# A change to a kernel

A Trainium2 kernel in raw Bass. Each change is traced through the code before it is run; then its result is given, and at the end why.

## The inputs

From the reference program:

~~~python
kernel_name = 'mk_seq_postln_d1_jaxref_r8_b89e8e'
~~~

The reference program's inputs, by name, type and shape:

~~~text
L0_attn_x: float32 [2, 1024, 128]
L0_attn_W_Iq: float32 [128, 128]
L0_attn_W_Ik: float32 [128, 128]
L0_attn_W_Iw: float32 [128, 4]
L0_attn_gate_bias: float32 [4]
L0_attn_head_bias: float32 [16]
L0_attn_W_q: float32 [128, 128]
L0_attn_W_k: float32 [128, 128]
L0_attn_W_v: float32 [128, 128]
L0_attn_W_gv: float32 [128, 128]
L0_attn_W_go: float32 [128, 128]
L0_attn_W_o: float32 [128, 128]
L0_attn_variance_ema: float32 []
L0_ffn_router_w: float32 [128, 14]
L0_ffn_w1: float32 [14, 128, 256]
L0_ffn_b1: float32 [14, 256]
L0_ffn_w2: float32 [14, 256, 128]
L0_ffn_b2: float32 [14, 128]
~~~

## The kernel

This version passes the check below. Parts that the changes do not touch are left out, as marked.

~~~python
import math
from contextlib import ExitStack, contextmanager
import numpy as np
import concourse.bass as bass
from concourse import mybir
ALU = mybir.AluOpType
ACT = mybir.ActivationFunctionType
AX = mybir.AxisListType
F32 = mybir.dt.float32
BF16 = mybir.dt.bfloat16
U32 = mybir.dt.uint32
FP8 = mybir.dt.float8e4
B, T, C = 2, 1024, 128
H, HD = 16, 8
IH, DI = 4, 32
HG = H // IH
# ... lines 17 to 19 left out
P = 128
TILES = T // P
N = B * TILES
# ... lines 23 to 33 left out
V_RING, SIDE_RING, TIE_RING, SOFT_RING = 4, 4, 3, 3
# ... lines 35 to 39 left out
def schedule(rounds):
# ... lines 41 to 52 left out
    for slot in range(heads + 4 * HG + H):
        u, r = divmod(slot, HG)
        t, at = divmod(slot, H)
# ... lines 56 to 100 left out
def build(nc, a, out):
    ctx = ExitStack()
    spots_dram = nc.dram_tensor("spots", (BLOCKS * P, ROW), F32).ap()
    with ctx:
        def sb(name, shape, dt=F32):
            return ctx.enter_context(nc.sbuf_tensor(name, shape, dt))
        def pb(name, shape, dt=F32):
            return ctx.enter_context(nc.psum_tensor(name, shape, dt))
        def sem(name):
            return ctx.enter_context(nc.semaphore(name))
        ident = sb("ident", [P, P])
# ... lines 112 to 114 left out
        w_rot = sb("w_rot", [P, 4 * P])
# ... lines 116 to 127 left out
        turned = sb("turned", [P, 2, 2 * P])
# ... lines 129 to 135 left out
        k_rows = sb("k_rows", [P, H, T], BF16)
# ... lines 137 to 139 left out
        left = sb("left", [P, T])
        scored = sb("scored", [P, V_RING, T])
# ... lines 142 to 149 left out
        soft_probs = sb("soft_probs", [P, SOFT_RING, T])
        turned_probs = sb("turned_probs", [P, 2, HG, T])
        indexer_gate = sb("indexer_gate", [P, N, IH])
        head_gate = sb("head_gate", [P, H])
        minus_gate = sb("minus_gate", [P, H])
# ... lines 155 to 178 left out
        x1 = rows[:, :, 0:C]
        earlier = sb("earlier", [P, P], BF16)
# ... lines 181 to 185 left out
        GROUP = 4
# ... lines 187 to 199 left out
        def carve(*shape):
            at, size = carved[0], math.prod(shape)
# ... lines 202 to 204 left out
        def carve_soft(*shape):
            at, size = carved_soft[0], math.prod(shape)
            carved_soft[0] += size
            part = soft[:, 1, at:at + size]
# ... lines 209 to 212 left out
        best, first, route_sum, slot = carve_soft(N), carve_soft(N), carve_soft(N), carve_soft(N)
        slot_id = carve_soft(N).bitcast(U32)
        blocks_of, blocks_to, base = carve_soft(E), carve_soft(E), carve_soft(E)
        expert_of, expert_int = carve_soft(BLOCKS), carve_soft(BLOCKS).bitcast(mybir.dt.int32)
        passed = carve_soft(BLOCKS, E)
# ... lines 218 to 244 stand in the diff
        p_turn = pb("p_turn", [P, T])
# ... lines 246 to 252 stand in the diff
        w1_loaded = [sem(f"w1_loaded{r}") for r in range(W_RING)]
        w2_loaded, b2_loaded = sem("w2_loaded"), sem("b2_loaded")
        route_const, spots_cleared = sem("route_const"), sem("spots_cleared")
        fx_made, fx_copied = sem("fx_made"), sem("fx_copied")
        router_made, route_step, route_exp, rank_made = (
            sem("router_made"), sem("route_step"), sem("route_exp"), sem("rank_made"))
        weights_made, slots_made, experts_made = sem("weights_made"), sem("slots_made"), sem("experts_made")
        scattered = sem("scattered")
        spots_loaded = [sem(f"spots_loaded{k}") for k in range(len(LOADS))]
# ... lines 262 to 270 stand in the diff
            tt(t2, xs[1], ys[2], ALU.mult, back=2)
            tt(e_, t1, p_, ALU.subtract, back=2)
            tt(t3, xs[2], ys[1], ALU.mult, back=2)
            tt(e_, e_, t2, ALU.add, back=2)
            tt(t1, xs[2], ys[2], ALU.mult, back=2)
            tt(e_, e_, t3, ALU.add, back=2)
            tt(e_, e_, t1, ALU.add)
        @contextmanager
        def where_needed(eng, general):
            if general:
# ... lines 281 to 284 left out
        def attention(general):
            tag = "_general" if general else ""
            ROUNDS = (K_MAX if general else K_MIN) // 8
            x_loaded = sem("x_loaded" + tag)
            xT_made, xT_copied = sem("xT_made" + tag), sem("xT_copied" + tag)
            rot_made, rot_used, rot_parts = sem("rot_made" + tag), sem("rot_used" + tag), sem("rot_parts" + tag)
            idx_made, idx_copied = sem("idx_made" + tag), sem("idx_copied" + tag)
            gates_made, gates_tanh, gates_ready, values_made = (
                sem("gates_made" + tag), sem("gates_tanh" + tag), sem("gates_ready" + tag), sem("values_made" + tag))
            rope_loaded = [sem(f"rope_loaded{r}" + tag) for r in range(2)]
            stacked = [sem(f"stacked{r}" + tag) for r in range(2)]
            STACK = 16 * 2 * len(PAIRS)
            means_made, spread_made = sem("means_made" + tag), sem("spread_made" + tag)
            clamped, keys_step, keys_scored = sem("clamped" + tag), sem("keys_step" + tag), sem("keys_scored" + tag)
            logits_made, logits_copied, exp_made, keys_made, tanh_made = (
                sem("logits_made" + tag), sem("logits_copied" + tag), sem("exp_made" + tag), sem("keys_made" + tag), sem("tanh_made" + tag))
            top_step, kept = sem("top_step" + tag), sem("kept" + tag)
            edge_step, sides_made = sem("edge_step" + tag), sem("sides_made" + tag)
            ties_marked, counted = sem("ties_marked" + tag), sem("counted" + tag)
# ... lines 304 to 306 left out
            scores_made, softened = sem("scores_made" + tag), sem("softened" + tag)
            probs_made, probs_turned, probs_ready = (
                sem("probs_made" + tag), sem("probs_turned" + tag), sem("probs_ready" + tag))
            values_done = sem("values_done" + tag)
            out_copied, out_upright = sem("out_copied" + tag), sem("out_upright" + tag)
            att_used, att_gated, att_turned, att_copied, mixed = (
                sem("att_used" + tag), sem("att_gated" + tag), sem("att_turned" + tag), sem("att_copied" + tag), sem("mixed" + tag))
            norm_step, norm_stats, norm_root, norm_done = (
                sem("norm_step" + tag), sem("norm_stats" + tag), sem("norm_root" + tag), sem("norm_done" + tag))
            def head_of(n, g, hh):
                return H * n + HG * g + hh
            def wide(m):
                return m // H % TILES >= 4
            def bank_of(m):
                return 0 if wide(m) else 512 * (m % 2)
            def bank_free(m):
                return m if wide(m) or m and wide(m - 1) else m - 1
# ... lines 324 to 330 stand in the diff
                    i = n % TILES
                    if n >= 2:
                        sp.wait_ge(rot_used, 2 * (n - 1))
                    sp.dma_start(rope[:, n % 2, :, :], a["rope"][:, i, :, :]).then_inc(rope_loaded[n % 2], 16)
                def stack(n):
                    b, i = divmod(n, TILES)
                    sp.wait_ge(rot_parts, 6 * (n + 1))
                    if b:
                        sp.wait_ge(scores_made, H * TILES)
                    if n >= Q_RING:
                        sp.wait_ge(scores_made, H * (n - Q_RING + 1))
                    for row, (qp, kp) in enumerate(PAIRS):
                        rows = slice(HD * row, HD * (row + 1))
                        sp.dma_start(q_stack[rows, n % Q_RING, :, :],
                                     parts[:, n % 2, qp, 0:P]).then_inc(stacked[n % 2], 16)
# ... lines 346 to 356 stand in the diff
                                          (expert_id[:], "expert_id"), (variance_ema[:], "variance_ema"),
                                          (rank[:], "rank")):
                            sp.dma_start(dst, a[name]).then_inc(loaded, 16)
                        sp.wait_ge(route_const, 2)
                        sp.dma_start(spots_dram.rearrange("(b p) c -> p b c", p=P),
                                     blank[:, :].unsqueeze(1).to_broadcast([P, BLOCKS, ROW])).then_inc(spots_cleared, 16)
# ... lines 363 to 370 left out
            def _(pe):
# ... lines 372 to 376 left out
                def project(n):
                    take_misc(xT_copied, n + 1)
                    if n == 0:
                        pe.wait_ge(x_loaded, 16)
                    nc.tensor.transpose(p_misc[:, 0:P], x1[:, n, :], ident[:]).then_inc(xT_made, 1)
                def rotate(n):
                    take_misc(rot_used, 2 * (n + 1))
                    for m in range(4):
                        last = nc.tensor.matmul(p_misc[:, m * P:(m + 1) * P], w_rot[:, m * P:(m + 1) * P],
                                                xT[:, n % 2, :], start=True, stop=True)
                    last.then_inc(rot_made, 1)
                def index(n):
                    take_misc(idx_copied, 2 * (n + 1))
                    for m in range(2):
                        last = nc.tensor.matmul(p_misc[:, m * P:(m + 1) * P], w_idx[:, m * P:(m + 1) * P],
                                                xT[:, n % 2, :], start=True, stop=True)
                    last.then_inc(idx_made, 1)
# ... lines 394 to 411 left out
                def scores(n, g, hh):
# ... lines 413 to 421 left out
                    for c in range(0, length, 512):
                        d = min(512, length - c)
                        at = bank_of(m) + c
# ... lines 425 to 430 left out
                def turn_probs(n, g, hh):
# ... lines 432 to 435 left out
                    for j in range(n % TILES + 1):
                        at = bank_of(m) + j * P
# ... lines 438 to 461 left out
                def upright(n):
                    take_misc(att_used, 2 * (n + 1))
                    pe.wait_ge(out_copied, n + 1)
                    for g in range(IH):
                        last = nc.tensor.transpose(p_misc[:, g * P:(g + 1) * P], out_turned[:, g, :], ident[:, :])
                    last.then_inc(out_upright, 1)
                def turn(n):
                    take_misc(att_copied, n + 1)
                    pe.wait_ge(att_gated, n + 1)
                    nc.tensor.transpose(p_misc[:, 0:P], attg[:, :], ident[:, :]).then_inc(att_turned, 1)
# ... lines 472 to 477 stand in the diff
                       "scores": scores, "turn_probs": turn_probs, "values": weigh_values,
                       "upright": upright, "turn": turn, "mix": mix}
                with where_needed(pe, general):
# ... lines 481 to 486 stand in the diff
                    act.wait_ge(xT_made, n + 1)
                    nc.scalar.copy(xT[:, n % 2, :], p_misc[:, 0:P]).then_inc(xT_copied, 1)
                def index(n):
                    b, i = divmod(n, TILES)
                    act.wait_ge(idx_made, n + 1)
                    nc.scalar.copy(q_idx[:, n % 2, :], p_misc[:, 0:P]).then_inc(idx_copied, 1)
                    nc.scalar.copy(k_idx[:, b, i * P:(i + 1) * P], p_misc[:, P:2 * P]).then_inc(idx_copied, 1)
                def gate_tanh(n):
# ... lines 495 to 497 left out
                    nc.scalar.activation(gates[:, n % 4, :], p_misc[:, P:GW], ACT.Tanh, scale=0.5).then_inc(gates_tanh, 1)
# ... lines 499 to 537 left out
                def tie(n, g, hh):
# ... lines 539 to 543 left out
                    nc.scalar.activation(ties[:, m % TIE_RING, 1:length + 1], side[:, m % SIDE_RING, 0:length],
                                         ACT.Tanh, scale=-32.0, bias=tie_bias[:, 0:1]).then_inc(ties_marked, 1)
                def probabilities(n, g, hh):
# ... lines 547 to 549 left out
                    p_ = soft_probs[:, m % SOFT_RING, 0:length]
                    nc.scalar.activation(p_, p_, ACT.Exp, scale=-1.0,
                                         bias=neg_max[:, m % (2 * HG):m % (2 * HG) + 1]).then_inc(probs_made, 1)
                def copy_probs(n, g, hh):
# ... lines 554 to 559 left out
                    at = bank_of(m)
                    nc.scalar.copy(turned_probs[:, u % 2, hh, 0:length], p_turn[:, at:at + length]).then_inc(probs_ready, 1)
# ... lines 562 to 564 left out
                        act.wait_ge(out_upright, n)
                    nc.scalar.copy(out_turned[:, :, :], p_val[:, :].rearrange("p (g t) -> p g t", g=IH)).then_inc(out_copied, 1)
# ... lines 567 to 572 stand in the diff
                       "gather": upright, "turn_copy": turn}
                with where_needed(act, general):
                    for step, *w in steps:
                        if step in run:
                            run[step](*w)
            @block.gpsimd
            def _(pool):
                def rotate(n):
                    pool.wait_ge(rot_used, 2 * (n + 1))
                    if n >= 2:
                        pool.wait_ge(stacked[n % 2], STACK * (n // 2))
                    base = 6 * n
                    nc.gpsimd.tensor_tensor(rotated[:, :], turned[:, 0, :], turned[:, 1, :], ALU.add).then_inc(rot_parts, 1)
                    pool.wait_ge(rot_parts, base + 1)
                    nc.gpsimd.tensor_copy(parts[:, n % 2, 0, :], rotated[:, :]).then_inc(rot_parts, 1)
                    pool.wait_ge(rot_parts, base + 2)
                    nc.gpsimd.tensor_tensor(rest[:, :], rotated[:, :], parts[:, n % 2, 0, :], ALU.subtract).then_inc(rot_parts, 1)
                    pool.wait_ge(rot_parts, base + 3)
                    nc.gpsimd.tensor_copy(parts[:, n % 2, 1, :], rest[:, :]).then_inc(rot_parts, 1)
                    pool.wait_ge(rot_parts, base + 4)
                    nc.gpsimd.tensor_tensor(rest[:, :], rest[:, :], parts[:, n % 2, 1, :], ALU.subtract).then_inc(rot_parts, 1)
                    pool.wait_ge(rot_parts, base + 5)
                    nc.gpsimd.tensor_copy(parts[:, n % 2, 2, :], rest[:, :]).then_inc(rot_parts, 1)
# ... lines 596 to 628 left out
                def find_spread(n):
                    if general:
                        return
# ... lines 632 to 638 stand in the diff
                        ins.then_inc(limits_step, 1)
                        count[0] += 1
                        pool.wait_ge(limits_step, count[0])
                    if n == 0:
                        count[0] = 0
# ... lines 644 to 646 left out
                        link(nc.gpsimd.tensor_tensor(head_share[:, :], head_gate[:, :], head_gate[:, :], ALU.mult))
                        link(nc.gpsimd.tensor_scalar(head_share[:, :], head_share[:, :], spread[:, 1, 0:1],
                                                     K_BASE / (4.0 * T), op0=ALU.mult, op1=ALU.mult))
# ... lines 650 to 652 left out
                    link(nc.gpsimd.tensor_scalar(s0, s0, float(T - length), 0.0, op0=ALU.mult, op1=ALU.add))
# ... lines 654 to 656 left out
                    link(nc.gpsimd.tensor_tensor(
                        limits[:, H * n:H * (n + 1)].rearrange("p (g h) -> p g h", g=IH),
                        head_share[:, :].rearrange("p (g h) -> p g h", g=IH),
                        s2.unsqueeze(2).to_broadcast([P, IH, HG]), ALU.mult))
                def score_keys(n, g, hh):
# ... lines 662 to 668 stand in the diff
                        pool.wait_ge(sides_made, m - V_RING + 1)
                    by_pieces(scored[:, m % V_RING, 0:length], keys[:, (IH * n + g) % 2, 0:length],
                              indexer_gate[:, n, g:g + 1], head_gate[:, HG * g + hh:HG * g + hh + 1],
                              ALU.mult, ALU.mult).then_inc(keys_scored, 1)
                def normalise(n):
                    pool.wait_ge(att_used, 2 * (n + 1))
                    nc.gpsimd.tensor_tensor(attg[:, :], att[:, :], gates[:, n % 4, P:2 * P], ALU.mult).then_inc(att_gated, 1)
# ... lines 676 to 697 stand in the diff
                    pool.wait_ge(norm_stats, 2)
                    nc.gpsimd.affine_select(out=ident[:, :], in_=ident[:, :], compare_op=ALU.not_equal, fill=1.0,
# ... lines 700 to 706 left out
                    nc.gpsimd.memset(minus_one[:, :], -1.0).then_inc(norm_stats, 1)
                    nc.gpsimd.memset(values[:, :, :, :], 1.0).then_inc(norm_stats, 1)
# ... lines 709 to 715 stand in the diff
                    pool.wait_ge(loaded, WEIGHTS)
                    nc.gpsimd.tensor_scalar(half_bias[:, :], gate_bias[:, :], 0.5, 0.0, op0=ALU.mult, op1=ALU.add).then_inc(const_made, 1)
# ... lines 718 to 720 left out
                    nc.gpsimd.iota(rows[:, :, C + 1:ROW].bitcast(mybir.dt.int32), [[P, N], [1, 1]], base=0,
# ... lines 722 to 726 left out
                run = {"rotate_parts": rotate, "gate_tanh": gate_half, "logits": logits, "soft": mean_of, "widen": exponentials, "values_of": score_keys, "limits": find_spread,
# ... lines 728 to 733 left out
            def _(dve):
                def rotate(n):
                    dve.wait_ge(rot_made, n + 1)
                    dve.wait_ge(rope_loaded[n % 2], 16 * (n // 2 + 1))
                    if n:
                        dve.wait_ge(rot_parts, 6 * (n - 1) + 1)
                    for m in range(2):
                        nc.vector.tensor_tensor(
                            turned[:, m, :].rearrange("p (a t) -> p a t", a=2),
                            p_misc[:, 2 * m * P:2 * (m + 1) * P].rearrange("p (a t) -> p a t", a=2),
                            rope[:, n % 2, m, :].unsqueeze(1).to_broadcast([P, 2, P]),
                            ALU.mult).then_inc(rot_used, 1)
# ... lines 746 to 751 left out
                def peak(n, g, r):
# ... lines 753 to 760 left out
                    nc.vector.max(top[:, 8 * r:8 * r + 8],
                                  left[:, 0:length] if r else keys[:, u % 2, 0:length]).then_inc(top_step, 1)
# ... lines 763 to 769 left out
                def edge(n, g):
                    u = IH * n + g
                    K = 8 * ROUNDS
                    heads = slice(HG * g, HG * (g + 1))
                    ts = top_scored[:, :, 0:K]
# ... lines 775 to 792 left out
                def need(n, g):
                    u = IH * n + g
                    K = 8 * ROUNDS
# ... lines 796 to 805 left out
                    if general:
                        nc.vector.scalar_tensor_tensor(places[:, :], limits[:, H * n + HG * g:H * n + HG * (g + 1)], 1.0,
                                                       places[:, :], ALU.mult, ALU.subtract).then_inc(edge_step, 1)
# ... lines 809 to 828 left out
                def exact_gates():
                    count = [0]
                    def wait_for(back):
                        if count[0] + 1 > back:
                            dve.wait_ge(exact_step, count[0] + 1 - back)
                        count[0] += 1
                    def tt(o, x_, y_, op, back=1):
                        wait_for(back)
                        nc.vector.tensor_tensor(o, x_, y_, op).then_inc(exact_step, 1)
                    def ts(o, x_, s1, s2, op0, op1=None):
                        wait_for(1)
                        if op1 is None:
# ... lines 841 to 850 stand in the diff
                        tt(t2, t1, s_, ALU.subtract)
                        tt(t3, t1, t2, ALU.subtract)
                        tt(t4, p_, t2, ALU.subtract, back=2)
                        tt(t3, s_, t3, ALU.subtract, back=2)
# ... lines 855 to 883 stand in the diff
                    ts(z, z, -87.0, None, ALU.max)
                    ts(n_, z, 1.44269504088896341, 12582912.0, ALU.mult, ALU.add)
                    ts(n_, n_, -12582912.0, None, ALU.add)
                    ts(r_, n_, -0.693359375, None, ALU.mult)
                    tt(r_, z, r_, ALU.add)
                    ts(rr, n_, 2.12194440e-4, None, ALU.mult)
                    tt(r_, r_, rr, ALU.add)
                    ts(y, r_, 1.9875691500e-4, 1.3981999507e-3, ALU.mult, ALU.add)
                    for c in (8.3334519073e-3, 4.1665795894e-2, 1.6666665459e-1):
# ... lines 893 to 900 stand in the diff
                    nc.vector.memset(rr, 5.0000001201e-1).then_inc(exact_step, 1)
                    fused(rr, y, r_, h1, l1, gate_tmp[:, 12, :], gate_tmp[:, 13, :])
# ... lines 903 to 919 stand in the diff
                    dve.wait_ge(scores_made, m + 1)
                    dve.wait_ge(kept, m + 1)
                    if m >= SOFT_RING:
                        dve.wait_ge(probs_turned, m - SOFT_RING + 1)
                    at = bank_of(m)
                    nc.vector.tensor_tensor_reduce(
                        soft_probs[:, m % SOFT_RING, 0:length], p_max[:, at:at + length],
                        side[:, m % SIDE_RING, 0:length], -1.0 / (SMALL * SMALL * math.sqrt(HD)), 3e38, ALU.add, ALU.min,
                        neg_max[:, m % (2 * HG):m % (2 * HG) + 1]).then_inc(softened, 1)
                def normalise(n):
                    dve.wait_ge(out_upright, n + 1)
                    v = p_misc[:, :].rearrange("p (h d) -> p h d", h=H)
                    nc.vector.reciprocal(inv_den[:, :].unsqueeze(2), v[:, :, HD:HD + 1]).then_inc(att_used, 1)
# ... lines 933 to 938 left out
                def mix(n):
                    dve.wait_ge(mixed, n + 1)
                    nc.vector.tensor_tensor(res[:, :], p_misc[:, 0:C], x1[:, n, :], ALU.add).then_inc(norm_step, 1)
# ... lines 942 to 947 left out
                def layernorm(n):
                    dve.wait_ge(norm_root, n + 1)
                    dve.wait_ge(xT_made, n + 1)
                    nc.vector.tensor_scalar(x1[:, n, :], res[:, :], mv[:, 0:1], rstd[:, 0:1],
# ... lines 952 to 959 stand in the diff
                run = {"rotate_turn": rotate, "gate_values": gate_values, "peak": peak, "strike": strike, "edge": edge,
                       "need": need, "count": count_ties, "keep": keep, "soften": soften,
# ... lines 962 to 968 stand in the diff
            stage = ExitStack()
            block = stage.enter_context(nc.Block())
            @block.vector
            def _(dve):
                count = [SHARES + 7 * N]
                def link(ins):
                    ins.then_inc(limits_step, 1)
                    count[0] += 1
                    dve.wait_ge(limits_step, count[0])
# ... lines 978 to 989 left out
            def _(pe):
                pe.wait_ge(limits_step, SHARES + 7 * N + 7)
                nc.tensor.transpose(p_misc[0:1, 0:P], limit_max[:, 0:1], ident[:, :]).then_inc(flag_made, 1)
            stage.close()
        SHARES = 4
# ... lines 995 to 1018 left out
        def _(pe):
# ... lines 1020 to 1077 left out
            run = {"turn_spots": turn_spots, "hidden": hidden_units, "expert_out": expert_out}
# ... lines 1079 to 1081 left out
        def _(act):
# ... lines 1083 to 1087 left out
            def turn_spots(g):
# ... lines 1089 to 1091 left out
                size = len(blocks_in(g)) * P
                nc.scalar.copy(spots_T[:, g % 2, 0:size], p_xT[g % 2][:, 0:size]).then_inc(spots_copied, 1)
# ... lines 1094 to 1103 left out
            run = {"turn_spots": turn_spots, "hidden": hidden_units}
# ... lines 1105 to 1108 left out
        def _(pool):
# ... lines 1110 to 1132 left out
            for r in range(2):
                pool.wait_ge(out_done[r], 16 * sum(len(blocks_in(g)) for g in range(r, GROUPS, 2)))
        @ffn_block.sync
        def _(sp):
            def load_hidden_weights(b):
                expert = sp.value_load(expert_int[0:1, b:b + 1], min_val=0, max_val=E - 1)
                if b >= W_RING:
                    sp.wait_ge(hid_made, b - W_RING + 1)
                sp.dma_start(w1[:, b % W_RING, :], a["w1"][:, bass.ds(expert * F, F)]).then_inc(w1_loaded[b % W_RING], 16)
            sp.dma_start(w2, a["w2"]).then_inc(w2_loaded, 16)
            sp.dma_start(b2, a["b2"]).then_inc(b2_loaded, 16)
            sp.wait_ge(experts_made, 1)
            for b in range(W_RING):
                load_hidden_weights(b)
            sp.wait_ge(scattered, 16 * N)
# ... lines 1148 to 1154 left out
        def _(dve):
            count = [0]
# ... lines 1157 to 1159 left out
            def step_done():
                dve.wait_ge(route_step, count[0])
# ... lines 1162 to 1182 left out
            nc.vector.reciprocal(rows[:, :, C:C + 1], route_sum[:, :].unsqueeze(2)).then_inc(weights_made, 1)
# ... lines 1184 to 1209 left out
            nc.vector.tensor_copy(slot_id, slot).then_inc(slots_made, 1)
# ... lines 1211 to 1218 left out
            def sums(g):
# ... lines 1220 to 1237 left out
                at = slice(GROUP * (g % 2), GROUP * (g % 2) + k)
                nc.vector.tensor_scalar(veps4[:, at].unsqueeze(2), mv4[:, at, 1:2], EPS, None,
                                        op0=ALU.add).then_inc(end_step, 2)
            def finish(g):
                dve.wait_ge(end_root, g + 1)
                if g >= 2:
                    dve.wait_ge(out_done[g % 2], 16 * sum(len(blocks_in(k)) for k in range(g % 2, g - 1, 2)))
                for b in blocks_in(g):
                    i = b % GROUP
                    at = GROUP * (g % 2) + i
# ... lines 1248 to 1257 left out
def rope_tables():
# ... lines 1259 to 1266 left out
    scale = f32(1.0) + f32(31.0) * ramp
# ... lines 1268 to 1274 left out
def kernel(**inputs):
# ... lines 1276 to 1282 left out
    arrays = {
        "x": v["L0_attn_x"].reshape(B * T, C),
        "w_rot": np.concatenate([wq[:, straight], wk[:, straight], wq[:, swapped], wk[:, swapped]], axis=1),
        "w_idx": np.concatenate([v["L0_attn_W_Iq"], v["L0_attn_W_Ik"]], axis=1),
        "w_gate": np.concatenate([v["L0_attn_W_v"], v["L0_attn_W_gv"], v["L0_attn_W_go"], v["L0_attn_W_Iw"]], axis=1),
        "rope": rope,
        "gate_bias": np.broadcast_to(v["L0_attn_gate_bias"], (P, IH)),
        "variance_ema": np.broadcast_to(v["L0_attn_variance_ema"].reshape(1, 1), (P, 1)),
        "rank": np.broadcast_to(np.arange(K_MAX, dtype=np.float32), (P, K_MAX)),
        "w_o": v["L0_attn_W_o"],
        "router": v["L0_ffn_router_w"],
        "w1": v["L0_ffn_w1"].transpose(1, 0, 2).reshape(P, E * F),
# ... lines 1295 to 1301 stand in the diff
    nc = _bacc.Bacc("TRN2", target_bir_lowering=False, num_devices=1)
    a, feed = {}, {}
    for name, array in arrays.items():
        array = np.ascontiguousarray(array)
        feed[f"in_{name}"] = array
        a[name] = nc.dram_tensor(f"in_{name}", array.shape, mybir.dt.from_np(array.dtype), kind="ExternalInput").ap()
    out = nc.dram_tensor("out", (B * T, C), F32, kind="ExternalOutput").ap()
    build(nc, a, out)
    r = _run(nc, [feed], core_ids=[0])
    return r.results[0]["out"].reshape(B, T, C)
~~~

## The check

Each version is built for the chip and then run in the instruction-level simulator with its race detector on. The run must end, and the outputs must be finite and agree with the reference within bounds. A version can fail by a data race, a semaphore race, a deadlock, NaN or inf, wrong values, a read of memory that it has not written, or a refusal by the build. The simulator fills memory that was never written with NaN and refuses most reads of bytes that still belong to an earlier tile.

## Change 1, to the kernel above

~~~diff
--- before.py
+++ after.py
@@ -218,27 +218,33 @@
         ones_row = carve_soft(P)[0:1, :]
         stats4, mv4, veps4, rstd4 = (carve_soft(2 * GROUP, 6), carve_soft(2 * GROUP, 2), carve_soft(2 * GROUP),
                                      carve_soft(2 * GROUP))
-        SPLITS, PRODUCT, SUM = 8, 9, 8
-        POOL_PRODUCTS = [j for j in range(1, C // 4) if j % 8 not in (0, 3, 6)]
-        def sums_done(j):
-            return SPLITS + 1 + SUM * j + PRODUCT * sum(k not in POOL_PRODUCTS for k in range(1, j + 1))
-        EXACT_STEPS = sums_done(C // 4 - 1) + 1 + 2 + 8 + 1 + 6 + 1 + 25 + 1 + 25 + 5 + 2
-        x_high = scored[:, 0:2, :].rearrange("p a (n c) -> p (a n) c", c=C)
-        early = turned_probs[:, :, :, :].rearrange("p b h t -> p (b h t)")
-        taken = [0]
-        def early_part(size):
-            at, taken[0] = taken[0], taken[0] + size
-            return early[:, at:at + size]
-        PRODUCT_RING = 4
-        x_low, x_tmp = (early_part(N * C).rearrange("p (n c) -> p n c", c=C) for _ in range(2))
-        wi_all = early_part(4 * IH * C).rearrange("p (m h c) -> p m h c", m=4, h=IH)
-        wi, wi_high, wi_low, wi_tmp = (wi_all[:, m, :, :] for m in range(4))
-        z_tmp = early_part(7 * N * IH * 4).rearrange("p (m n h l) -> p m n h l", m=7, n=N, h=IH)
-        z_products = soft_probs[:, 0:2, :].rearrange("p a t -> p (a t)").rearrange(
-            "p (m n h l) -> p m n h l", m=2 * PRODUCT_RING, n=N, h=IH)
-        z_parts = soft_probs[:, 2, 0:3 * N * IH * 4].rearrange("p (m n h l) -> p m n h l", m=3, n=N, h=IH)
-        gate_tmp = x_tmp.rearrange("p n c -> p (n c)")[:, 0:15 * (N * IH + H)].rearrange("p (m n) -> p m n", m=15)
-        power = turned[:, 0, 0:N * IH + H].bitcast(mybir.dt.int32)
+        LANES, TERMS, CHUNK = 4, C // 4, 2
+        CHUNKS, COLS = TERMS // CHUNK, 2 * P
+        CHUNK_RING, TERM_RING = 8, 4
+        HIGH_BITS = -(1 << 12)
+        PIECES = [range(0, 1), range(1, 2), range(2, 4), range(4, 8), range(8, CHUNKS)]
+        x_lane = turned_probs[:, :, :, :].rearrange("p b h t -> p (b h t)").rearrange("p (k c) -> p k c", k=CHUNKS)
+        halves = k_rows[:, :, :].rearrange("p h t -> p (h t)").bitcast(F32).rearrange(
+            "p (a r c) -> p a r c", a=2, r=CHUNK_RING)
+        x_high, x_low = halves[:, 0, :, :], halves[:, 1, :, :]
+        terms = scored[:, :, :].rearrange("p v t -> p (v t)")[:, 0:4 * TERM_RING * COLS].rearrange(
+            "p (r m c) -> p r m c", r=TERM_RING, m=4)
+        sums = soft_probs[:, :, :].rearrange("p a t -> p (a t)").rearrange("p (m c) -> p m c", c=COLS)
+        whole, error, chain = sums[:, 0:TERM_RING, :], sums[:, TERM_RING:2 * TERM_RING, :], sums[:, 2 * TERM_RING:, :]
+        error_tmps = [left[:, m * COLS:(m + 1) * COLS] for m in range(2)]
+        lanes = left[:, 2 * COLS:3 * COLS]
+        lane_pairs = left[:, 3 * COLS:4 * COLS].rearrange("p (m n h) -> p m n h", m=4, n=N)
+        w_lane = sb("w_lane", [P, 3, TERMS])
+        gate_tmp = scored[:, :, :].rearrange("p v t -> p (v t)")[:, 0:16 * (N * IH + H)].rearrange(
+            "p (m n) -> p m n", m=16)
+        def term_of(x_, j):
+            k = j // CHUNK
+            at = j % CHUNK * COLS
+            return (x_[:, k, :] if x_ is x_lane else x_[:, k % CHUNK_RING, :])[:, at:at + COLS]
+        def piece_of(k):
+            return next(i for i, ks in enumerate(PIECES) if k in ks)
+        def chained(j):
+            return 2 + 8 * j
         head_bias = sb("head_bias", [P, H])
         p_log = pb("p_log", [P, T])
         p_max = pb("p_max", [P, T])
@@ -246,7 +252,11 @@
         p_val = pb("p_val", [P, 512])
         p_misc = pb("p_misc", [P, 512])
         loaded, const_made, exact_step = sem("weights_loaded"), sem("const_made"), sem("exact_step")
-        product_step, gate_inputs = sem("product_step"), sem("gate_inputs")
+        gate_inputs, exact_made = sem("gate_inputs"), sem("exact_made")
+        lane_loaded = [sem(f"lane_loaded{k}") for k in range(len(PIECES))]
+        high_made, low_made = sem("high_made"), sem("low_made")
+        terms_made, error_step, errors_made = sem("terms_made"), sem("error_step"), sem("errors_made")
+        sums_done, sums_turned = sem("sums_done"), sem("sums_turned")
         val_cleared = sem("val_cleared")
         limits_step, flag_made = sem("limits_step"), sem("flag_made")
         out_done = [sem(f"out_done{r}") for r in range(2)]
@@ -262,9 +272,6 @@
         spots_made, spots_copied = sem("spots_made"), sem("spots_copied")
         hid_made, hid_ready, out_made, out_used = sem("hid_made"), sem("hid_ready"), sem("out_made"), sem("out_used")
         end_step, end_root, end_made = sem("end_step"), sem("end_root"), sem("end_made")
-        def lane_factors(j):
-            return ([v[:, :, 4 * j:4 * j + 4].unsqueeze(2).to_broadcast([P, N, IH, 4]) for v in (x1, x_high, x_low)],
-                    [v[:, :, 4 * j:4 * j + 4].unsqueeze(1).to_broadcast([P, N, IH, 4]) for v in (wi, wi_high, wi_low)])
         def exact_product(tt, p_, e_, t1, t2, t3, xs, ys):
             tt(t1, xs[1], ys[1], ALU.mult)
             tt(p_, xs[0], ys[0], ALU.mult, back=2)
@@ -324,7 +331,7 @@
             steps = schedule(ROUNDS)
             attention_stage = ExitStack()
             block = attention_stage.enter_context(nc.Block())
-            WEIGHTS = 16 * 10
+            WEIGHTS = 16 * 11
             @block.sync
             def _(sp):
                 def load_rope(n):
@@ -346,11 +353,14 @@
                         sp.dma_start(k_rows[rows, :, i * P:(i + 1) * P],
                                      parts[:, n % 2, kp, P:2 * P]).then_inc(stacked[n % 2], 16)
                 with where_needed(sp, general):
+                    if not general:
+                        sp.dma_start(w_lane[:, 0, :], a["w_lane"]).then_inc(gate_inputs, 16)
+                        for piece, ks in enumerate(PIECES):
+                            sp.dma_start(x_lane[:, ks.start:ks.stop, :],
+                                         a["x_lane"][:, ks.start:ks.stop, :]).then_inc(lane_loaded[piece], 16)
                     sp.dma_start(x1, a["x"].rearrange("(n p) c -> p n c", p=P)).then_inc(x_loaded, 16)
                     if not general:
-                        for dst, name in ((wi, "wi"), (head_bias[:], "head_bias")):
-                            sp.dma_start(dst, a[name]).then_inc(gate_inputs, 16)
-                        for dst, name in ((w_rot[:], "w_rot"),
+                        for dst, name in ((head_bias[:], "head_bias"), (w_rot[:], "w_rot"),
                                           (w_idx[:], "w_idx"), (w_gate[:], "w_gate"),
                                           (gate_bias[:], "gate_bias"), (w_o[:], "w_o"), (router[:], "router"),
                                           (b1[:], "b1"),
@@ -472,6 +482,11 @@
                 def mix(n):
                     take_misc(norm_step, 4 * n + 1)
                     nc.tensor.matmul(p_misc[:, 0:C], attT[:, :], w_o[:, :], start=True, stop=True).then_inc(mixed, 1)
+                def turn_sums():
+                    pe.wait_ge(sums_done, 1)
+                    for half_ in range(2):
+                        nc.tensor.transpose(p_turn[:, half_ * P:(half_ + 1) * P], chain[:, 3, half_ * P:(half_ + 1) * P],
+                                            ident[:, :]).then_inc(sums_turned, 1)
                 pe.wait_ge(const_made, 1)
                 pe.wait_ge(loaded, WEIGHTS)
                 run = {"project": project, "rotate": rotate, "index": index, "gates": gate_products, "logits": logits,
@@ -481,6 +496,8 @@
                     for step, *w in steps:
                         if step in run:
                             run[step](*w)
+                        if (step, *w) == ("rotate", 0) and not general:
+                            turn_sums()
             @block.scalar
             def _(act):
                 def project(n):
@@ -567,6 +584,32 @@
                 def turn(n):
                     act.wait_ge(att_turned, n + 1)
                     nc.scalar.copy(attT[:, :], p_misc[:, 0:P]).then_inc(att_copied, 1)
+                def exact_terms():
+                    act.wait_ge(gate_inputs, 16)
+                    act.wait_ge(exact_step, 2)
+                    w_all, w_high, w_low = (w_lane[:, m, :] for m in range(3))
+                    for j in range(TERMS):
+                        w = slice(j, j + 1)
+                        k = j // CHUNK
+                        if j % CHUNK == 0:
+                            act.wait_ge(lane_loaded[piece_of(k)], 16)
+                        if j > TERM_RING:
+                            act.wait_ge(exact_step, chained(j - TERM_RING))
+                            act.wait_ge(errors_made, j - TERM_RING)
+                        made = nc.scalar.activation(whole[:, j % TERM_RING, :] if j else p_turn[:, 0:COLS],
+                                                    term_of(x_lane, j), ACT.Copy, scale=w_all[:, w])
+                        if j:
+                            act.wait_ge(high_made, k + 1)
+                            for m, w_ in enumerate((w_high, w_low)):
+                                nc.scalar.activation(terms[:, j % TERM_RING, m, :], term_of(x_high, j), ACT.Copy,
+                                                     scale=w_[:, w])
+                            act.wait_ge(low_made, k + 1)
+                            for m, w_ in enumerate((w_high, w_low)):
+                                made = nc.scalar.activation(terms[:, j % TERM_RING, 2 + m, :], term_of(x_low, j), ACT.Copy,
+                                                            scale=w_[:, w])
+                        made.then_inc(terms_made, 1)
+                if not general:
+                    exact_terms()
                 act.wait_ge(const_made, 3)
                 run = {"project_copy": project, "index_copy": index, "gate_tanh": gate_tanh, "logits": logits, "soft": soft_gate,
                        "exp": exponentials, "spread": spread_of, "side": side_of_edge, "tie": tie, "prob": probabilities, "copy_probs": copy_probs,
@@ -632,7 +675,7 @@
                     length = (n % TILES + 1) * P
                     u = slice(IH * n, IH * (n + 1))
                     if n == 0:
-                        pool.wait_ge(exact_step, EXACT_STEPS)
+                        pool.wait_ge(exact_made, 1)
                     pool.wait_ge(spread_made, IH * (n + 1))
                     count = [SHARES + 7 * n]
                     def link(ins):
@@ -662,7 +705,7 @@
                     length = (n % TILES + 1) * P
                     m = H * n + HG * g + hh
                     if m == 0:
-                        pool.wait_ge(exact_step, EXACT_STEPS)
+                        pool.wait_ge(exact_made, 1)
                     if hh == 0:
                         pool.wait_ge(keys_made, IH * n + g + 1)
                     if m >= V_RING:
@@ -676,22 +719,34 @@
                 def layernorm(n):
                     pool.wait_ge(norm_step, 4 * n + 4)
                     nc.gpsimd.tensor_tensor(rstd[:, :], veps[:, :], half[:, 0:1], ALU.pow).then_inc(norm_root, 1)
-                def exact_products():
-                    count = [0]
-                    def tt(o, x_, y_, op, back=1):
-                        if count[0] + 1 > back:
-                            pool.wait_ge(product_step, count[0] + 1 - back)
-                        made = nc.gpsimd.tensor_tensor(o, x_, y_, op)
-                        count[0] += 1
-                        made.then_inc(product_step, 1)
-                    pool.wait_ge(exact_step, SPLITS)
-                    for number, j in enumerate(POOL_PRODUCTS):
-                        slot = number % PRODUCT_RING
-                        if number >= PRODUCT_RING:
-                            pool.wait_ge(exact_step, sums_done(POOL_PRODUCTS[number - PRODUCT_RING]))
-                        xs, ws = lane_factors(j)
-                        exact_product(tt, z_products[:, 2 * slot], z_products[:, 2 * slot + 1],
-                                      *(z_parts[:, m] for m in range(3)), xs, ws)
+                def lower_half(k):
+                    r = k % CHUNK_RING
+                    pool.wait_ge(high_made, k + 1)
+                    if k >= CHUNK_RING:
+                        pool.wait_ge(terms_made, CHUNK * (k - CHUNK_RING + 1))
+                    nc.gpsimd.tensor_tensor(x_low[:, r, :], x_lane[:, k, :], x_high[:, r, :],
+                                            ALU.subtract).then_inc(low_made, 1)
+                def exact_errors():
+                    for k in range(3):
+                        lower_half(k)
+                    for j in range(1, TERMS):
+                        r = j % TERM_RING
+                        pool.wait_ge(terms_made, j + 1)
+                        if j > TERM_RING:
+                            pool.wait_ge(exact_step, chained(j - TERM_RING))
+                        if j > 2:
+                            pool.wait_ge(errors_made, j - 2)
+                        error_tmp = error_tmps[j % 2]
+                        first = 3 * (j - 1)
+                        nc.gpsimd.tensor_tensor(error_tmp, terms[:, r, 0, :], whole[:, r, :], ALU.subtract).then_inc(error_step, 1)
+                        pool.wait_ge(error_step, first + 1)
+                        nc.gpsimd.tensor_tensor(error_tmp, error_tmp, terms[:, r, 1, :], ALU.add).then_inc(error_step, 1)
+                        pool.wait_ge(error_step, first + 2)
+                        nc.gpsimd.tensor_tensor(error_tmp, error_tmp, terms[:, r, 2, :], ALU.add).then_inc(error_step, 1)
+                        pool.wait_ge(error_step, first + 3)
+                        nc.gpsimd.tensor_tensor(error[:, r, :], error_tmp, terms[:, r, 3, :], ALU.add).then_inc(errors_made, 1)
+                        if j % 2 and 3 <= (j + 5) // 2 < CHUNKS:
+                            lower_half((j + 5) // 2)
                 if not general:
                     nc.gpsimd.memset(ident[:, :], 0.0).then_inc(norm_stats, 1)
                     nc.gpsimd.memset(future[:, :], 0.0).then_inc(norm_stats, 1)
@@ -709,7 +764,7 @@
                     pool.wait_ge(norm_stats, 9)
                     nc.gpsimd.memset(blank[:, 0:C + 1], 0.0).then_inc(route_const, 1)
                     nc.gpsimd.memset(blank[:, C + 1:ROW], NOWHERE).then_inc(route_const, 1)
-                    exact_products()
+                    exact_errors()
                     nc.gpsimd.tensor_copy(ident_b[:, :], ident[:, :]).then_inc(const_made, 1)
                     nc.gpsimd.tensor_scalar(future_low[:, :], future[:, :], 2.0 ** 40 / -FUTURE, 0.0, op0=ALU.mult, op1=ALU.add).then_inc(norm_stats, 1)
                     pool.wait_ge(norm_stats, 10)
@@ -841,10 +896,8 @@
                             nc.vector.tensor_scalar(o, x_, s1, None, op0=op0).then_inc(exact_step, 1)
                         else:
                             nc.vector.tensor_scalar(o, x_, s1, s2, op0=op0, op1=op1).then_inc(exact_step, 1)
-                    def split(high, low, x_, tmp):
-                        ts(tmp, x_, 4097.0, None, ALU.mult)
-                        tt(low, tmp, x_, ALU.subtract)
-                        tt(high, tmp, low, ALU.subtract)
+                    def split(high, low, x_):
+                        ts(high.bitcast(mybir.dt.int32), x_.bitcast(mybir.dt.int32), HIGH_BITS, None, ALU.bitwise_and)
                         tt(low, x_, high, ALU.subtract)
                     def add_once_rounded(s_, p_, e_, t1, t2, t3, t4):
                         tt(t1, s_, p_, ALU.add)
@@ -855,29 +908,57 @@
                         tt(t3, t3, t4, ALU.add)
                         tt(t3, t3, e_, ALU.add)
                         tt(s_, t1, t3, ALU.add)
-                    xa, xh, xl = x1, x_high[:, :, :], x_low[:, :, :]
-                    split(xh, xl, xa, x_tmp[:, :, :])
-                    split(wi_high[:, :, :], wi_low[:, :, :], wi[:, :, :], wi_tmp[:, :, :])
-                    lanes = [z_tmp[:, m, :, :, :] for m in range(7)]
-                    s_, p_, e_, t1, t2, t3, t4 = lanes
-                    for j in range(C // 4):
-                        if j == 0:
-                            xs, ws = lane_factors(0)
-                            tt(s_, xs[0], ws[0], ALU.mult)
-                        elif j not in POOL_PRODUCTS:
-                            exact_product(tt, p_, e_, t1, t2, t3, *lane_factors(j))
-                            add_once_rounded(s_, p_, e_, t1, t2, t3, t4)
+                    def upper_half(k):
+                        dve.wait_ge(lane_loaded[piece_of(k)], 16)
+                        if k >= CHUNK_RING:
+                            dve.wait_ge(terms_made, CHUNK * (k - CHUNK_RING + 1))
+                            dve.wait_ge(low_made, k - CHUNK_RING + 1)
+                        nc.vector.tensor_scalar(x_high[:, k % CHUNK_RING, :].bitcast(mybir.dt.int32),
+                                                x_lane[:, k, :].bitcast(mybir.dt.int32), HIGH_BITS, None,
+                                                op0=ALU.bitwise_and).then_inc(high_made, 1)
+                    dve.wait_ge(gate_inputs, 16)
+                    split(w_lane[:, 1, :], w_lane[:, 2, :], w_lane[:, 0, :])
+                    for k in range(5):
+                        upper_half(k)
+                    in_psum = [p_turn[:, m * COLS:(m + 1) * COLS] for m in range(3)]
+                    s_, t2, v = in_psum
+                    t1, t3, t4, final = (chain[:, m, :] for m in range(4))
+                    dve.wait_ge(terms_made, 1)
+                    for j in range(1, TERMS):
+                        p_, e_ = whole[:, j % TERM_RING, :], error[:, j % TERM_RING, :]
+                        dve.wait_ge(terms_made, j + 1)
+                        tt(t1, s_, p_, ALU.add)
+                        tt(t2, t1, s_, ALU.subtract)
+                        tt(t3, t1, t2, ALU.subtract)
+                        tt(t4, p_, t2, ALU.subtract, back=2)
+                        tt(v, s_, t3, ALU.subtract, back=2)
+                        tt(v, v, t4, ALU.add)
+                        dve.wait_ge(errors_made, j)
+                        tt(v, v, e_, ALU.add)
+                        if j < TERMS - 1:
+                            tt(s_, t1, v, ALU.add)
                         else:
-                            number = POOL_PRODUCTS.index(j)
-                            slot = number % PRODUCT_RING
-                            dve.wait_ge(product_step, PRODUCT * (number + 1))
-                            add_once_rounded(s_, z_products[:, 2 * slot], z_products[:, 2 * slot + 1], t1, t2, t3, t4)
-                    tt(p_[:, :, :, 0:2], s_[:, :, :, 0:4:2], s_[:, :, :, 1:4:2], ALU.add)
+                            wait_for(1)
+                            nc.vector.tensor_tensor(final, t1, v, ALU.add).then_inc(sums_done, 1)
+                            count[0] -= 1
+                        if j % 2 == 0 and 5 <= (j + 8) // 2 < CHUNKS:
+                            upper_half((j + 8) // 2)
+                    dve.wait_ge(loaded, WEIGHTS)
+                    rotate(0)
+                    for half_ in range(2):
+                        dve.wait_ge(sums_turned, half_ + 1)
+                        wait_for(1)
+                        nc.vector.tensor_copy(
+                            lanes.rearrange("p (b a m) -> p b a m", b=N // 2, a=2)[:, :, half_, :],
+                            p_turn[:, half_ * P:(half_ + 1) * P].rearrange("p (b m) -> p b m", b=N // 2)).then_inc(exact_step, 1)
+                    by_lane = lanes.rearrange("p (n l) -> p n l", l=LANES)
+                    pairs = lane_pairs.rearrange("p m n h -> p (m n h)")[:, 0:2 * N * IH].rearrange("p (n l) -> p n l", l=2)
+                    tt(pairs, by_lane[:, :, 0:4:2], by_lane[:, :, 1:4:2], ALU.add)
                     g_ = [gate_tmp[:, m, :] for m in range(12)]
                     z, n_, r_, rr, y, p_, e_, t1, t2, t3, h1, l1 = g_
                     t4 = gate_tmp[:, 14, :]
-                    tt(z[:, 0:N * IH].rearrange("p (n h) -> p n h", n=N).unsqueeze(3), lanes[1][:, :, :, 0:1],
-                       lanes[1][:, :, :, 1:2], ALU.add)
+                    power = gate_tmp[:, 15, :].bitcast(mybir.dt.int32)
+                    tt(z[:, 0:N * IH].unsqueeze(2), pairs[:, :, 0:1], pairs[:, :, 1:2], ALU.add)
                     wait_for(1)
                     nc.vector.tensor_copy(z[:, N * IH:], head_bias[:, :]).then_inc(exact_step, 1)
                     ts(z, z, -1.0, 87.0, ALU.mult, ALU.min)
@@ -893,8 +974,8 @@
                         tt(y, y, r_, ALU.mult)
                         ts(y, y, c, None, ALU.add)
                     def fused(s_, x_, y_, hx, lx, hy, ly):
-                        split(hx, lx, x_, t1)
-                        split(hy, ly, y_, t1)
+                        split(hx, lx, x_)
+                        split(hy, ly, y_)
                         exact_product(tt, p_, e_, t1, t2, t3, (x_, hx, lx), (y_, hy, ly))
                         add_once_rounded(s_, p_, e_, t1, t2, t3, t4)
                     wait_for(1)
@@ -903,17 +984,17 @@
                     tt(y, r_, r_, ALU.mult)
                     fused(r_, rr, y, h1, l1, gate_tmp[:, 12, :], gate_tmp[:, 13, :])
                     ts(r_, r_, 1.0, None, ALU.add)
-                    ts(power[:, :], n_, float(1 << 23), float(127 << 23), ALU.mult, ALU.add)
-                    tt(r_, r_, power[:, :].bitcast(F32), ALU.mult)
+                    ts(power, n_, float(1 << 23), float(127 << 23), ALU.mult, ALU.add)
+                    tt(r_, r_, power.bitcast(F32), ALU.mult)
                     ts(r_, r_, 1.0, None, ALU.add)
                     wait_for(1)
                     nc.vector.reciprocal(indexer_gate[:, :, :],
                                          r_[:, 0:N * IH].rearrange("p (n h) -> p n h", n=N)).then_inc(exact_step, 1)
                     wait_for(1)
                     nc.vector.reciprocal(head_gate[:, :], r_[:, N * IH:]).then_inc(exact_step, 1)
-                    ts(minus_gate[:, :], head_gate[:, :], -1.0, None, ALU.mult)
-                    dve.wait_ge(exact_step, EXACT_STEPS)
-                    assert count[0] == EXACT_STEPS, count[0]
+                    wait_for(1)
+                    nc.vector.tensor_scalar(minus_gate[:, :], head_gate[:, :], -1.0, None, op0=ALU.mult).then_inc(exact_made, 1)
+                    dve.wait_ge(exact_made, 1)
                 def soften(n, g, hh):
                     length = (n % TILES + 1) * P
                     m = head_of(n, g, hh)
@@ -952,8 +1033,6 @@
                                             op0=ALU.subtract, op1=ALU.mult).then_inc(norm_done, 1)
                 if not general:
                     nc.vector.memset(p_val[:, :], 0.0).then_inc(val_cleared, 1)
-                    dve.wait_ge(x_loaded, 16)
-                    dve.wait_ge(gate_inputs, 32)
                     exact_gates()
                 dve.wait_ge(loaded, WEIGHTS)
                 dve.wait_ge(const_made, 3)
@@ -962,7 +1041,7 @@
                        "normalise": normalise, "residual": mix, "layernorm": layernorm}
                 with where_needed(dve, general):
                     for step, *w in steps:
-                        if step in run:
+                        if step in run and (general or (step, *w) != ("rotate_turn", 0)):
                             run[step](*w)
             attention_stage.close()
         def find_limits():
@@ -1295,7 +1374,10 @@
         "w2": v["L0_ffn_w2"].reshape(2 * E, P, P).transpose(1, 0, 2),
         "b1": v["L0_ffn_b1"].reshape(2 * E, P).T,
         "b2": v["L0_ffn_b2"].reshape(1, E * P),
-        "wi": np.broadcast_to(v["L0_attn_W_Iw"].T, (P, IH, C)),
+        "x_lane": np.broadcast_to(v["L0_attn_x"].reshape(8, 256, 32, 4).transpose(0, 3, 2, 1)[:, None],
+                                  (8, IH, 4, 32, 256)).reshape(P, 16, 512),
+        "w_lane": np.broadcast_to(v["L0_attn_W_Iw"].reshape(32, 4, IH).transpose(2, 1, 0)[None],
+                                  (8, IH, 4, 32)).reshape(P, 32),
         "head_bias": np.broadcast_to(v["L0_attn_head_bias"], (P, H)),
         "expert_id": np.broadcast_to(np.arange(E, dtype=np.float32), (P, E)),
     }
~~~

### Trace

1. The hunks in order.
 - Aliases: `x_lane` on turned_probs; `x_high`/`x_low` on k_rows; `terms` and `gate_tmp` on scored; `whole`, `error`, `chain` on soft_probs; `error_tmps`, `lanes`, `lane_pairs` on left. New buffer: `w_lane`.
 - Semaphores: product_step goes; exact_made, lane_loaded, high_made, low_made, terms_made, error_step, errors_made, sums_done, sums_turned come.
 - lane_factors is removed; WEIGHTS becomes 16*11.
 - SP loads w_lane, five pieces of x_lane, and moves head_bias to `loaded`.
 - PE adds `turn_sums` into p_turn. ACT adds `exact_terms`. Pool swaps products for `exact_errors` and waits exact_made.
 - DVE: mask split, chain in p_turn, early rotate(0), lane copies, exact_made at the end, skipped rotate_turn 0.
 - Host: x_lane and w_lane arrays.

2. Sizes. N=16, IH=4, HG=4. turned_probs holds 2*4*1024 = 8192 floats = 16*512. k_rows is 16*1024 bf16 = 8192 floats = 2*8*512. terms takes 4*4*256 = 4096, all of scored. sums is 12*256 = 3072, all of soft_probs. left holds 4*256. gate_tmp takes 16*80 = 1280. w_lane adds 384 bytes. Every view fits.

3. Layout. Host partition index is b*16+h*4+l, with column (j, t) for channel 4j+l and row b*256+t. After transposing half a, p_turn holds [t, (b,h,l)]. The copy goes to `lanes` at (b, a, h*4+l), so tile n=2b+a. `by_lane` then has 64 groups of four lanes, `pairs` [P,64,2], z [P,64,1]. w_lane is (h,l,j), which matches.

4. Arithmetic. The mask -4096 keeps 12 significant bits and leaves at most 12 in the low part, so the four partial products are exact in fp32. Pool forms hh - whole + hl + lh + ll, the product error. Is the mask immediate raw? The Trainium skill, in its DVE operands page, says bit-vector mode takes the immediate as a raw pattern; the dtype on both sides is int32. No fault appears there.

5. PSUM operands on DVE. s_, t2, v lie in p_turn; t1, t3, t4 and final lie in SBUF. `tt(t2, t1, s_)`, `tt(t3, t1, t2)`, `tt(v, s_, t3)`, `tt(v, v, t4)`, `tt(s_, t1, v)` each have one PSUM input. All are fp32 outputs. Legal.

6. exact_step count. The weight split gives 2. Each j adds 8, so j=1 ends at 10 = chained(1), and j=2 at 18 = chained(2). At j=31 seven steps count (to 249), and final increments sums_done with count restored to 249. The first lane copy waits exact_step 249, which holds. With back=2, t4 needs t2, and v needs t3; both are covered.

7. Rings. ACT at j=5 rewrites slot 1 after chained(1) and errors_made 1; at j=4 slot 0 was never used, since j=0 went to p_turn. Pool at j=5 rewrites error slot 1 after chained(1). error_tmp at j=3 waits errors_made 1; error_step reads 3(j-1)+1..3. `upper_half(8)` comes at DVE j=8, waiting terms_made 2 and low_made 1, the last readers of chunk 0. `upper_half` reaches 15 at j=22; `lower_half` reaches 15 at j=25. Act j=30 needs chunk 15's low part, issued after pool j=25, which needs terms_made 26. The last act trip, j=31, waits chained(27). No cycle shows.

8. Could early rotate(0) deadlock? DVE waits rot_made 1. PE's rotate follows project(0) and ACT's copy; ACT reaches that after exact_terms and const_made 3, which pool gives after exact_errors and `loaded`. None of these needs the DVE beyond its chain. SP reaches rope loading after route_const 2, incremented before exact_errors. PE's turn_sums needs sums_done, already issued by DVE before rotate(0). Free of a cycle. The 11 names in the list agree with 16*11.

9. Reuse afterwards. k_rows is overwritten by stack(0) after rot_parts 6, and pool's rotate follows exact_errors, which waited terms_made 32. `scored` and turned_probs are refilled only behind exact_made. gate_tmp is written after the chain saw errors_made 31. Whether left-out lines clear k_rows early cannot be seen. head_bias is read after `loaded`; power no longer sits in turned, so rotate(0)'s result is safe.

10. turn_sums and its reader. PE issues two transposes: half 0 into p_turn[:, 0:128], half 1 into p_turn[:, 128:256], each `.then_inc(sums_turned, 1)`. Both lie in bytes 0..1023 of the first 2 KiB bank. DVE does `dve.wait_ge(sums_turned, half_ + 1)`, so for half_=0 it waits only 1, then reads p_turn[:, 0:128]. What orders that read after the second transpose? rotate(0) waits rot_made, which PE raised before turn_sums. wait_for(1) concerns DVE alone. PE has no wait between its two transposes. Nothing orders them: sums_turned 1 says only that the first finished.

11. Do the byte ranges matter? They are disjoint, but the Trainium skill, in its PSUM page, says a TensorE write and a VectorE read of one bank and quadrant at once collide even at disjoint columns, and asks for guarding by bank. All four quadrants are touched by both. In likely time, rotate(0)'s two products on DVE delay the copy past the second transpose, so the overlap is possible rather than certain; an order-based detector would still report it. The second copy waits 2 and is covered.

12. Other PSUM meetings: DVE's rotate(0) reads p_misc while PE writes p_turn, different banks; ACT's j=0 write to p_turn is closed by `dve.wait_ge(terms_made, 1)`, and all chain reads by sums_done.

13. Weighing: rings, counts, layout and waits close. The one pair left open is the half-0 copy against the half-1 transpose in one bank. The forecast is a data race by PSUM bank conflict, with doubt only over whether the detector judges by bank and by order rather than by bytes or actual time.

Verdict before the run: it fails with a data race (chance of passing: 42 in 100).

### Result

The version failed with a data race.

~~~text
PsumBankConflict: PSUM bank conflict (core 0): DVE READ(p_turn) and the earlier PE WRITE(p_turn) both use PSUM bank 4, partitions 0-31, and nothing orders them: the earlier instruction is PE instruction #7 and engine DVE is only synchronized with PE instructions through #6.
Prior Instruction I-344 :  PE Matmult out=[dt.float32@p_turn_set+128:[[1024, 128], [1, 128]]] in=[dt.float32@ident_set:[[128, 128], [1, 128]], dt.float32@soft_probs_set+2944:[[3072, 128], [1, 128]]] start_tensor_calc=True stop_tensor_calc=True is_transpose=True tile_size=(128, 128) tile_position=(0, 0)  update:S[sums_turned]++1
Current Instruction I-11769 : DVE TensorCopy wait:S[exact_step]>=249 out=[dt.float32@left_set+512:[[1024, 128], [32, 8], [1, 16]]] in=[dt.float32@p_turn_set:[[1024, 128], [1, 128]]]  update:S[exact_step]++1
~~~

## Trying a fix

Steps 10 and 11 found this fault: the DVE `TensorCopy` I-11769 reads `p_turn` from column 0 having synchronized through PE instruction #6, while I-344, PE #7, writes from column 128 of the same bank 4. Both copies must therefore wait for `sums_turned` to reach 2.

~~~diff
--- before.py
+++ after.py
@@ -947,5 +947,5 @@
                     rotate(0)
                     for half_ in range(2):
-                        dve.wait_ge(sums_turned, half_ + 1)
+                        dve.wait_ge(sums_turned, 2)
                         wait_for(1)
                         nc.vector.tensor_copy(
~~~

With the wait at 2, both transposes precede either copy, so no TensorE write to bank 4 stays open. PE raises both increments without waiting on a DVE copy, so no cycle arises, and `exact_step` counts are unchanged. The remaining doubt is what the early stop hid: the gate arithmetic in `scored`, reuse of `k_rows` and `left`, and code in left-out lines. The printed waits appear to cover those, which favours a pass. Chance of passing: 82 in 100.

The patched version passed the check.

The pass confirms the cause and that no further fault shows in the simulator; the patched version was not run on a chip. The patch cures the fault: both transposes now complete before either copy. It gives up the overlap of the half-0 copy with the half-1 transpose, which is the unsafe one. The word "must" before the run was too strong: holding the second transpose until the half-0 copy is done would order the pair as well, and another bank for half 1 would part it (neither was run). In `rotate` and `index`, PE already raises the semaphore on the last matmul only, so those printed places need no mending.

## Why change 1 failed

The Trainium skill's PSUM page gives the deciding rule: guard by bank and quadrant, since disjoint columns still collide. Before the change nothing was exposed: the lanes were summed in SBUF by DVE with Pool's products, without PE.

By that page a real overlap raises `PSUM_COLLISION` on a chip and can spoil the read. The two products of `rotate(0)` stand before the copy and may hide the overlap, but no wait guarantees that (not run).

The trace in hindsight. The forecast was right. Step 10 decided it by asking what orders the half-0 read after the second transpose, and step 11 supplied the bank rule. Recounted, step 6 holds: 2 + 8 per term with the last step left out gives 249. So does step 8's list of 11 names. The result settles step 13's doubt: for two engines in PSUM, the checker judges by bank and quadrant and by recorded order, not by bytes or elapsed time. The patched version's pass supports the closings of steps 6 to 9 in the simulator only. Step 9 left open whether unprinted lines touch `k_rows` early; step 11's timing remark was an estimate.

To carry over. Where two engines access one PSUM bank, check that every pair of their accesses to the same bank and quadrant is ordered one way or the other, reads and disjoint columns included. A wait for the first of several TensorE writes does not order the later ones against the read that follows it.
